# A change to a kernel

A Trainium2 kernel in raw Bass. Each change is traced through the code before it is run; then its result is given, and at the end why.

## The inputs

From the reference program:

~~~python
kernel_name = 'mk_adj_preln_d2_adj_r2_e12f38'
~~~

The reference program's inputs, by name, type and shape:

~~~text
x: float32 [10000, 128]
adj: float32 [10000, 10000]
L0_gnn_item_feat: float32 [10000, 128]
L0_gnn_W_item: float32 [128, 128]
L0_gnn_b_item: float32 [128]
L0_gnn_W_user: float32 [128, 128]
L0_gnn_b_user: float32 [128]
L1_gnn_gcn_w: float32 [128, 128]
L1_gnn_gcn_b: float32 [128]
L1_gnn_ln_g: float32 [128]
L1_gnn_ln_b: float32 [128]
L1_gnn_w_in: float32 [128, 512]
L1_gnn_conv_w: float32 [256, 4]
L1_gnn_conv_b: float32 [256]
L1_gnn_w_xp: float32 [256, 40]
L1_gnn_w_dt: float32 [8, 256]
L1_gnn_b_dt: float32 [256]
L1_gnn_A_log: float32 [256, 16]
L1_gnn_D_skip: float32 [256]
L1_gnn_w_out: float32 [256, 128]
~~~

## The kernel

This version passes the check below. Parts that the changes do not touch are left out, as marked.

~~~python
from contextlib import ExitStack
import concourse.bass as bass
from concourse import mybir
ALU = mybir.AluOpType
ACT = mybir.ActivationFunctionType
F32 = mybir.dt.float32
BF16 = mybir.dt.bfloat16
F32R = mybir.dt.float32r
CONSTS = 7
P = 128
D = 128
NODES = 10000
CW = 512
NC = -(-NODES // CW)
LASTW = NODES - (NC - 1) * CW
FULL = NODES // P
REST = NODES - FULL * P
GT = 3
NG = FULL // GT
RING = 5
FEAT_LOADS = 4
SPLIT = 6
STEPS = 16
NS = 16
DI = 256
HALF = DI // P
RANK = 8
TAPS = 4
EPS = 1e-5
FRONT_ACT = ["h", "square", "lnvar", "rstd", "norm", "norm_hi", "xc0", "xc1", "tap0", "tap1", "z0", "z1",
             "xabs", "xexp", "xln", "xsig", "dt_signed", "bc_hi", "bc_mid",
             "raw0", "abs0", "raw1", "abs1", "dexp", "dln", "zabs", "zexp", "zln", "zsig"]
FRONT_DVE = ["centre", "scaled", "norm_lo", "conv0", "conv1", "conv2", "conv3", "conv4", "conv5", "xmin",
             "dt_pair", "bc_rest", "bc_low", "one_e", "dt", "zmin"]
FRONT_POOL = ["u", "lost", "log", "dtu", "gate"]
FRONT_PE = ["gcn", "mean", "var", "xc0", "xc1", "z0", "z1", "dbc", "dt0", "dt1"]
class Count:
    def __init__(self, i, a, b):
        self.i, self.a, self.b = i, a, b
    def __add__(self, n):
        return Count(self.i, self.a, self.b + n)
    def __sub__(self, n):
        return Count(self.i, self.a, self.b - n)
    def __mul__(self, n):
        return Count(self.i, self.a * n, self.b * n)
def val(c):
    if isinstance(c, Count):
        assert c.b > 0, "a wait that isn't above zero in the first turn"
        return c.i * c.a + c.b if c.b else c.i * c.a
    return c
def act_at(c, name):
    return c * len(FRONT_ACT) + FRONT_ACT.index(name) + 1
def dve_at(c, name):
    return c * len(FRONT_DVE) + FRONT_DVE.index(name) + 1
def pool_at(c, name):
    return c * len(FRONT_POOL) + FRONT_POOL.index(name) + 1
def pe_at(c, name):
    return c * len(FRONT_PE) + FRONT_PE.index(name) + 1
def known(c, least):
    return c is not None and (not isinstance(c, int) or c >= least)
def row_tiles(w):
    return [(r, min(P, w - r * P)) for r in range(-(-w // P))]
def row_parts(w):
    whole, rest = divmod(w, P)
    return [(P, 0, whole)] + ([(rest, whole, whole + 1)] if rest else [])
def gnn_mamba(nc, adj_main, adj_last, adj_rest, x, featT, w_itemT, b_item, w_userT, b_user,
              gcn_w, gcn_b, ln_g, ln_b, w_in, conv_w, conv_b, w_xp, w_dt4, dt_rule, b_dt, A_log, D_skip, w_out, out):
    with ExitStack() as ctx:
        sbuf_start = nc.sbuf_base
        def sem(name):
            return ctx.enter_context(nc.semaphore(name))
        x1_dram = nc.dram_tensor("x1_dram", (NODES, D), F32, kind="Internal").ap()
        ctx.enter_context(nc.sbuf_tensor("all_sbuf", [P, (nc.sbuf_usable_end - nc.sbuf_base) // 4 - 32], F32))
        top = {"both": -(-sbuf_start // 32) * 32}
        def place(where, name, shape, dt=F32):
            size = 2 if dt == BF16 else 4
            for n in shape[1:]:
                size *= n
            t = nc.alloc_sbuf_tensor_at(name, shape, dt, offset=top[where])
            top[where] += -(-size // 32) * 32
            assert top[where] <= nc.sbuf_usable_end, (name, top[where] - nc.sbuf_usable_end)
            return t
        def both(name, shape, dt=F32):
            return place("both", name, shape, dt)
        adjb = both("adjb", [P, RING + 1, GT, CW])
        adjr = both("adjr", [REST, 2, CW])
        node_h = both("node_h", [P, (FULL + 1) * D])
        ident = both("ident", [P, P])
        mean_w = both("mean_w", [P, P])
        gcn_w_s = both("gcn_w_s", [P, D])
        w_in_hi = both("w_in_hi", [P, 2 * DI], F32R)
        w_in_lo = both("w_in_lo", [P, 2 * DI], F32R)
# ... lines 93 to 119 left out
        def rows4(name):
            return place("layer0", name, [P, CW])
# ... lines 122 to 125 left out
        aggT = agg_w[:, :]
        item_raw = [agg_w, x1_w]
        w_in_raw = user_w
        small_raw = userT
        w_itemT_s = place("layer0", "w_itemT_s", [P, D])
        w_userT_s = place("layer0", "w_userT_s", [P, D])
        bias_b = place("layer0", "bias_b", [P, 2, D])
        def pair(name):
            return place("layer1", name, [P, HALF, CW])
        pick = place("layer1", "pick", [P, 2 * NS, P], BF16)
        u = [pair(f"u{k}") for k in range(2)]
        dt = [pair(f"dt{k}") for k in range(2)]
        dtu = [pair(f"dtu{k}") for k in range(2)]
        gate = [pair(f"gate{k}") for k in range(2)]
        ta, tb, gh = pair("ta"), pair("tb"), pair("gh")
        g_s, h_s = gh[:, 0, :], gh[:, 1, :]
        norm_hi = place("layer1", "norm_hi", [P, CW], F32R)
        norm_lo = place("layer1", "norm_lo", [P, CW], F32R)
        parts = [place("layer1", f"parts{k}", [P, CW], BF16) for k in range(2)]
        rest_s = place("layer1", "rest_s", [P, CW])
        dt_pair = place("layer1", "dt_pair", [4 * RANK, CW], F32R)
        x1_in = place("layer1", "x1_in", [P, CW])[:, :].rearrange("p (r d) -> p r d", d=D)
        xc = place("layer1", "xc", [P, HALF, CW + TAPS - 1])
        decay = [pair(f"decay{k}") for k in range(2)]
        drive = [pair(f"drive{k}") for k in range(4)]
        hist = [pair(f"hist{k}") for k in range(2)]
        ysum = [pair(f"ysum{k}") for k in range(2)]
        def bank(name):
            return ctx.enter_context(nc.psum_tensor(name, [P, CW], F32))
        acc = [bank(f"acc{i}") for i in range(2)]
# ... lines 156 to 165 left out
        item_kept = sem("item_kept")
        item_split = sem("item_split")
        slot_in = [sem(f"adj_in{i}") for i in range(RING + 1)]
        rest_in = sem("rest_in")
        group_used = sem("group_used")
        tile_used = sem("tile_used")
        adj_hi_ready = sem("adj_hi_ready")
        adj_split = sem("adj_split")
        item_hi_ready = sem("item_hi_ready")
        item_rest_ready = sem("item_rest_ready")
        w_in_raw_in = sem("w_in_raw_in")
        weights_hi = sem("weights_hi")
        weights_lo = sem("weights_lo")
        pick_cleared = sem("pick_cleared")
        pick_ready = sem("pick_ready")
        acc_full = sem("acc_full")
        acc_read = sem("acc_read")
        x_loaded = sem("x_loaded")
        user_bn = sem("user_bn")
# ... lines 185 to 199 left out
        node_ready = sem("node_ready")
# ... lines 201 to 203 left out
        front_act = sem("front_act")
        front_dve = sem("front_dve")
# ... lines 206 to 224 left out
        def width(c):
            return LASTW if isinstance(c, int) and c == NC - 1 else CW
        def slot_of(g):
            return (g % RING, g // RING) if g < NG - 1 else (RING, 0)
        TURNS = [(NG - 1) // RING] * RING + [1]
        def rounds(fori, one_round):
            def at(f):
                one_round(*[k if 0 <= k < NC else None for k in (f + 1, f, f - 1, f - 2)], f % 2)
            for f in range(-1, 4):
                at(f)
            with fori(0, (NC - 6) // 2) as i:
                for k in range(2):
                    one_round(Count(i, 2, 5 + k), Count(i, 2, 4 + k), Count(i, 2, 3 + k), Count(i, 2, 2 + k), k)
            for f in range(NC - 2, NC + 2):
                at(f)
        def chunks0(fori, one_chunk):
            for c in range(3):
                one_chunk(c, c % 2)
            with fori(0, (NC - 4) // 2) as i:
                one_chunk(Count(i, 2, 3), 1)
                one_chunk(Count(i, 2, 4), 0)
            one_chunk(NC - 1, (NC - 1) % 2)
        item_banks = b_all + c_all
        def items_at(g, all_so_far):
            return [k for k in range(NC) if (4 * k // GT <= g if all_so_far else 4 * k // GT == g)]
        def scan_index(s, f, n):
            return (s, n) if n < NS else (f, n - NS)
        def settled(engine):
            engine.wait_ge(consts, CONSTS)
        @block.sync
        def _(sp):
            def load_feat(k):
                cut = NC // FEAT_LOADS * 4 * P
                e = min((k + 1) * cut, NODES)
                sp.dma_start(node_h[:, k * cut:e], featT[:, k * cut:e]).then_inc(feat_in[k], 16)
            sp.dma_start(w_itemT_s[:, :], w_itemT).then_inc(weights_in, 16)
            load_feat(0)
            sp.dma_start(small_raw[0:1, DI:DI + D], b_item.rearrange("(a n) -> a n", a=1)).then_inc(weights_in, 16)
            sp.dma_start(small_raw[0:1, DI + D:DI + 2 * D], b_user.rearrange("(a n) -> a n", a=1)).then_inc(weights_in, 16)
            sp.dma_start(w_userT_s[:, :], w_userT).then_inc(weights_in, 16)
            sp.dma_start(small_raw[0:4 * RANK, 0:DI], w_dt4).then_inc(weights_in, 16)
            sp.dma_start(dt_rule_c[:, :], dt_rule).then_inc(weights_in, 16)
            sp.dma_start(w_in_raw[:, :], w_in).then_inc(w_in_raw_in, 16)
# ... lines 268 to 305 left out
            def chunk0(c, par):
                for g in range(NG):
                    if not known(c, 1) and g in (1, 6, 13):
                        load_feat((0, 1, 6, 13).index(g))
                    load_adj(0, c, g, par)
                    if g == 18 and known(c, 1):
                        store_x1(c - 1)
                    if g == 0:
                        load_x(c, par)
# ... lines 315 to 343 left out
            def store_out(t, par):
                sp.wait_ge(out_ready, val(t + 1))
                w = width(t)
                if w == CW:
                    sp.dma_start(out[bass.ds(val(t * CW), CW), :].rearrange("(r p) d -> p r d", p=P), x1_in
                                 ).then_inc(out_stored, 16)
                else:
                    whole = w // P * P
                    sp.dma_start(out[t * CW:t * CW + whole, :].rearrange("(r p) d -> p r d", p=P),
                                 x1_in[:, 0:w // P, :]).then_inc(out_stored, 16)
                    sp.dma_start(out[t * CW + whole:NODES, :], x1_in[0:w - whole, w // P, :]
                                 ).then_inc(out_stored, 16)
            def one_round(a, f, s, t, par):
                for g in range(NG):
                    if a is not None:
                        load_adj(1, a, g, 1 - par)
                    if t is not None and g == 2:
                        load_x1(t, par)
                    if t is not None and g == 18:
                        store_out(t, par)
                    if f is None and s is None and t is None and g == 16:
                        store_x1(NC - 1)
                        sp.wait_ge(x1_stored, (NC + 1) * 16)
# ... lines 367 to 369 left out
        def _(pool):
# ... lines 371 to 379 left out
            for k in range(NC):
                n_ = min(4, FULL - 4 * k)
                at_ = slice(4 * k * D, (4 * k + n_) * D)
                pool.wait_ge(item_hi_ready, k + 1)
                nc.gpsimd.tensor_tensor(item_lo[:, at_], item_raw[k % 2][:, 0:n_ * D], item_hi[:, at_].bitcast(F32),
                                        ALU.subtract).then_inc(item_split, 1)
            ld = [(gcn_w_s[:, :], gcn_w),
                  (w_out_s[:, :, :], w_out.rearrange("(h p) d -> p h d", p=P)),
# ... lines 388 to 398 left out
            for dst, src in ld:
                pool.dma_start(dst, src).then_inc(weights1_in, 16)
            def add_up(s, n, par):
                if s is None or n == 0:
                    return
                pool.wait_ge(weighed, val(s * NS + (n + 1)))
                if n > 1:
                    pool.wait_ge(summed, val(s * (NS - 1) + (n - 1)))
                w = width(s)
                y = ysum[par][:, :, 0:w]
                nc.gpsimd.tensor_tensor(y, y, drive[n % 4][:, :, 0:w], ALU.add).then_inc(summed, 1)
            def one_round(a, f, s, t, par):
                if f is None and s is None and t is None:
                    pool.wait_ge(acc_full, NC)
                    nc.gpsimd.memset(pick[:, :, :], 0.0).then_inc(pick_cleared, 1)
                    for k in range(3):
                        pool.wait_ge(pick_cleared, k + 1)
                        nc.gpsimd.affine_select(out=pick[:, :, :], in_=pick[:, :, :], compare_op=ALU.not_equal,
                                                fill=1.0, base=-32 * (k + 1), pattern=[[-1, 2 * NS], [0, P]],
                                                channel_multiplier=1).then_inc(pick_cleared if k < 2 else pick_ready, 1)
                for n in range(STEPS):
                    if n == 0:
                        add_up(t, NS - 1, par)
                    elif f is None or n not in (8, 12, 14):
                        add_up(s, n - 1, 1 - par)
                    if t is not None and n == 3:
                        pool.wait_ge(skip_added, val(t * 2 + 2))
                        pool.wait_ge(front_pool, val(pool_at(t, "gate")))
                        w = width(t)
                        y = ysum[par][:, :, 0:w]
                        nc.gpsimd.tensor_tensor(y, y, gate[par][:, :, 0:w], ALU.mult).then_inc(gated, 1)
                    if f is None:
                        continue
                    w = width(f)
                    if n == 8:
                        pool.wait_ge(front_act, val(act_at(f, "xsig")))
                        nc.gpsimd.tensor_tensor(u[par][:, :, 0:w], u[par][:, :, 0:w], ta[:, :, 0:w],
                                                ALU.mult).then_inc(front_pool, 1)
                        add_up(s, n - 1, 1 - par)
                    if n == 12:
                        pool.wait_ge(front_dve, val(dve_at(f, "one_e")))
                        pool.wait_ge(front_act, val(act_at(f, "dln")))
                        nc.gpsimd.tensor_tensor(gh[:, :, 0:w], ta[:, :, 0:w], gh[:, :, 0:w],
                                                ALU.subtract).then_inc(front_pool, 1)
                        pool.wait_ge(front_pool, val(pool_at(f, "lost")))
                        nc.gpsimd.tensor_tensor(tb[:, :, 0:w], tb[:, :, 0:w], gh[:, :, 0:w],
                                                ALU.add).then_inc(front_pool, 1)
                        add_up(s, n - 1, 1 - par)
                    if n == 14:
                        pool.wait_ge(front_dve, val(dve_at(f, "dt")))
                        if known(f, 2):
                            pool.wait_ge(drive_ready, val((f - 1) * NS))
                        nc.gpsimd.tensor_tensor(dtu[par][:, :, 0:w], dt[par][:, :, 0:w], u[par][:, :, 0:w],
                                                ALU.mult).then_inc(front_pool, 1)
                        add_up(s, n - 1, 1 - par)
                    if n == 15:
                        pool.wait_ge(front_act, val(act_at(f, "zsig")))
                        nc.gpsimd.tensor_tensor(gate[par][:, :, 0:w], gate[par][:, :, 0:w], ta[:, :, 0:w],
                                                ALU.mult).then_inc(front_pool, 1)
            rounds(pool.Fori, one_round)
        @block.scalar
        def _(act):
# ... lines 461 to 468 left out
            def item_part1(k):
                n_ = min(4, FULL - 4 * k)
                act.wait_ge(item_kept, k + 1)
                nc.scalar.activation(item_hi[:, 4 * k * D:(4 * k + n_) * D], item_raw[k % 2][:, 0:n_ * D],
                                     ACT.Copy).then_inc(item_hi_ready, 1)
            def take_lnv(k, w, stat, count):
                act.wait_ge(stat, val(count))
                for rows, a, b in row_parts(w):
                    ins = nc.scalar.activation(lnv[0:rows, k, a:b], moments[0:rows, k, a:b, 1], ACT.Ln,
                                               bias=eps_c[0:rows, :])
                return ins
            def take_rstd(k, w, lnv_done, count):
                act.wait_ge(lnv_done, val(count))
                for rows, a, b in row_parts(w):
                    ins = nc.scalar.activation(rstd4[0:rows, k, a:b], lnv[0:rows, k, a:b], ACT.Exp, scale=-0.5)
                return ins
            def normed(k, w, src, shift_done, count, write):
                act.wait_ge(shift_done, val(count))
                for r, rows in row_tiles(w):
                    ins = nc.scalar.activation(write(r, rows), src[0:rows, r, :], ACT.Relu,
                                               bias=nmr4[0:rows, k, r:r + 1], scale=rstd4[0:rows, k, r:r + 1])
                return ins
            def keep_acc(c, cc, par, dst):
                w = width(c)
                act.wait_ge(acc_full, val(cc + 1))
                return nc.scalar.activation(dst[:, 0:w], acc[par][:, 0:w], ACT.Copy)
            def node_rows(c):
                node = node_h[:, :].rearrange("p (t d) -> p t d", d=D)
                if isinstance(c, int):
                    write = lambda r, rows: node[0:rows, c * 4 + r, :]
                else:
                    write = lambda r, rows: node_h[0:rows, bass.ds(val(c * CW + r * D), D)]
                normed(1, width(c), x1_s, x1_shift, c + 1, write).then_inc(node_ready, 1)
            def split_hi(c, g, w):
                slot, turn = slot_of(g)
                act.wait_ge(slot_in[slot], val((c * TURNS[slot] + turn + 1) * 16))
                for j in range(GT):
                    t = g * GT + j
                    if t >= SPLIT or known(c, 1):
                        act.wait_ge(tile_used, val(c * FULL + t - SPLIT + 1))
                    nc.scalar.activation(adj_hi[:, t % SPLIT, 0:w], adjb[:, slot, j, 0:w], ACT.Copy
                                         ).then_inc(adj_hi_ready, 1)
            def chunk0(c, par):
                w = width(c)
                for g in range(NG):
# ... lines 514 to 534 left out
                    if g == 17:
                        if known(c, 1):
                            act.wait_ge(rows_done, val(c))
                        act.wait_ge(userT_done, val(c + 1))
                        nc.scalar.activation(userT[:, 0:w], misc[1][:, 0:w], ACT.Copy).then_inc(userT_kept, 1)
                    if known(c, 1) and g == 19:
                        node_rows(c - 1)
# ... lines 542 to 546 left out
            def decays(c, m, par):
                if c is None:
                    return
                if m == 0:
                    act.wait_ge(front_dve, val(dve_at(c, "dt")))
                if m >= 2 or known(c, 1):
                    act.wait_ge(scanned, val(c * NS + (m - 1)))
                w = width(c)
                for h in range(HALF):
                    ins = nc.scalar.activation(decay[m % 2][:, h, 0:w], dt[par][:, h, 0:w], ACT.Exp,
                                               scale=Aneg_c[:, h, m:m + 1])
                ins.then_inc(decay_ready, 1)
            def keep_state(c, m):
                if c is None:
                    return
                act.wait_ge(scanned, val(c * NS + (m + 1)))
                w = width(c)
                nc.scalar.activation(state[:, m, :], hist[m % 2][:, :, w - 1], ACT.Copy).then_inc(state_kept, 1)
            def one_round(a, f, s, t, par):
                if f is None and s is None and t is None:
                    act.wait_ge(rows_done, NC - 1)
                    keep_acc(NC - 1, NC - 1, (NC - 1) % 2, aggT).then_inc(acc_read, 1)
                    take_lnv(1, LASTW, x1_stat, NC).then_inc(x1_lnv, 1)
                    take_rstd(1, LASTW, x1_lnv, NC).then_inc(x1_rstd, 1)
                    node_rows(NC - 1)
                    return
                for n in range(STEPS):
                    c, m = scan_index(s, f, n + 1)
                    if n + 1 < NS:
                        decays(c, m, 1 - par)
                    c, m = (t, NS - 1) if n == 0 else (s, n - 1)
                    keep_state(c, m)
                    if f is None:
                        continue
                    w = width(f)
                    if n == 0:
                        if known(f, 1):
# ... lines 584 to 589 left out
                    if n == 2:
                        act.wait_ge(front_dve, val(dve_at(f, "centre")))
                        nc.scalar.activation(g_s[:, 0:w], h_s[:, 0:w], ACT.Square).then_inc(front_act, 1)
                    if n == 3:
# ... lines 594 to 598 left out
                    if n == 4:
                        act.wait_ge(front_dve, val(dve_at(f, "scaled")))
                        nc.scalar.activation(h_s[:, 0:w], h_s[:, 0:w], ACT.Identity, bias=ln_b_c[:, :],
                                             scale=ln_g_c[:, :]).then_inc(front_act, 1)
                        act.wait_ge(front_act, val(act_at(f, "norm")))
                        nc.scalar.activation(norm_hi[:, 0:w], h_s[:, 0:w], ACT.Copy).then_inc(front_act, 1)
                    if n == 5:
                        for h in range(HALF):
# ... lines 607 to 674 left out
        def _(dve):
# ... lines 676 to 696 left out
            def stat_ops(k, w, src):
                for r, rows in row_tiles(w):
                    ins = nc.vector.bn_stats(stats[0:rows, k, r, :], src[0:rows, r, :])
                return ins
            def aggr_ops(k, w):
                for r, rows in row_tiles(w):
                    ins = nc.vector.bn_aggr(moments[0:rows, k, r, :], stats[0:rows, k, r, :])
                return ins
            def shift_ops(k, w):
                for rows, a, b in row_parts(w):
                    ins = nc.vector.scalar_tensor_tensor(out=nmr4[0:rows, k, a:b], in0=moments[0:rows, k, a:b, 0],
                                                         scalar=-1.0, in1=rstd4[0:rows, k, a:b],
                                                         op0=ALU.mult, op1=ALU.mult)
                return ins
            def rows_bias(c):
                dve.wait_ge(rows_done, val(c + 1))
                if known(c, 1):
                    dve.wait_ge(x1_stored, val(c * 16))
                    dve.wait_ge(node_ready, val(c))
                m = misc[0][:, :].rearrange("p (r d) -> p r d", d=D)
                for rows, a, b in row_parts(width(c)):
                    ins = nc.vector.tensor_tensor(x1_s[0:rows, a:b, :], m[0:rows, a:b, :],
                                                  bias_b[0:rows, 1:2, :].broadcast_to([rows, b - a, D]), ALU.add)
                ins.then_inc(rows_biased, 1)
            def rows_x1(c, par):
                dve.wait_ge(rows_biased, val(c + 1))
                for rows, a, b in row_parts(width(c)):
                    ins = nc.vector.scalar_tensor_tensor(out=x1_s[0:rows, a:b, :], in0=x1_s[0:rows, a:b, :],
                                                         scalar=0.0, in1=x_in[par][0:rows, a:b, :],
                                                         op0=ALU.max, op1=ALU.add)
                ins.then_inc(x1_ready, 1)
            def rows_stats(c):
                dve.wait_ge(x1_ready, val(c + 1))
                stat_ops(1, width(c), x1_s).then_inc(x1_bn, 1)
            def rows_moments(c):
                settled(dve)
                dve.wait_ge(x1_bn, val(c + 1))
                aggr_ops(1, width(c)).then_inc(x1_stat, 1)
            def rows_shift(c):
                dve.wait_ge(x1_rstd, val(c + 1))
                shift_ops(1, width(c)).then_inc(x1_shift, 1)
            def split_lo(c, g, w):
                slot, _ = slot_of(g)
                for j in range(GT):
                    t = g * GT + j
                    dve.wait_ge(adj_hi_ready, val(c * FULL + t + 1))
                    nc.vector.tensor_tensor(adj_lo[:, t % SPLIT, 0:w], adjb[:, slot, j, 0:w],
                                            adj_hi[:, t % SPLIT, 0:w].bitcast(F32), ALU.subtract
                                            ).then_inc(adj_split, 1)
# ... lines 746 to 776 left out
            def drives(c, m, par):
                if c is None:
                    return
                dve.wait_ge(b_spread, val(c * NS + (m + 1)))
                if m == 0:
                    dve.wait_ge(front_pool, val(pool_at(c, "dtu")))
                if m >= 4 or known(c, 1):
                    dve.wait_ge(scanned, val(c * NS + (m - 3)))
                if m >= 5:
                    dve.wait_ge(summed, val(c * (NS - 1) + (m - 4)))
                elif m < 4 and known(c, 1):
                    dve.wait_ge(summed, val((c - 1) * (NS - 1) + (m + 12)))
                w = width(c)
                nc.vector.tensor_tensor(drive[m % 4][:, :, 0:w], dtu[par][:, :, 0:w],
                                        b_all[m % 2][:, None, 0:w].broadcast_to([P, HALF, w]),
                                        ALU.mult).then_inc(drive_ready, 1)
            def scans(c, m):
                if c is None:
                    return
                w = width(c)
                dve.wait_ge(decay_ready, val(c * NS + (m + 1)))
                dve.wait_ge(drive_ready, val(c * NS + (m + 1)))
                if m >= 2 or known(c, 1):
                    dve.wait_ge(weighed, val(c * NS + (m - 1)))
                    dve.wait_ge(state_kept, val(c * NS + (m - 1)))
                for h in range(HALF):
                    ins = nc.vector.tensor_tensor_scan(hist[m % 2][:, h, 0:w], decay[m % 2][:, h, 0:w],
                                                       drive[m % 4][:, h, 0:w], state[:, m, h:h + 1],
                                                       ALU.mult, ALU.add)
                ins.then_inc(scanned, 1)
# ... lines 807 to 813 left out
                if m == 0:
                    dst = ysum[par]
                    if known(c, 2):
                        dve.wait_ge(projected, val(c - 1))
                nc.vector.tensor_tensor(dst[:, :, 0:w], hist[m % 2][:, :, 0:w],
                                        c_all[m % 2][:, None, 0:w].broadcast_to([P, HALF, w]),
                                        ALU.mult).then_inc(weighed, 1)
            def one_round(a, f, s, t, par):
                if f is None and s is None and t is None:
                    rows_bias(NC - 1)
                    rows_x1(NC - 1, (NC - 1) % 2)
                    rows_stats(NC - 1)
                    rows_moments(NC - 1)
                    rows_shift(NC - 1)
                    dve.wait_ge(node_ready, NC)
                    nc.vector.memset(xc[:, :, 0:TAPS - 1], 0.0).then_inc(conv_tail, 1)
                    dve.wait_ge(x1_stored, (NC + 1) * 16)
                    return
                for n in range(STEPS):
                    if n + 1 < NS:
                        drives(s, n + 1, 1 - par)
                    scans(s, n)
                    if n == 0:
                        weighs(t, NS - 1, par)
                    else:
                        weighs(s, n - 1, 1 - par)
                    if t is not None and n == 2:
                        w = width(t)
                        dve.wait_ge(summed, val((t + 1) * (NS - 1)))
# ... lines 843 to 858 left out
                    if n == 2:
                        dve.wait_ge(front_pe, val(pe_at(f, "mean")))
                        nc.vector.tensor_tensor(h_s[:, 0:w], h_s[:, 0:w], misc[1][:, 0:w],
                                                ALU.subtract).then_inc(front_dve, 1)
                    if n == 3:
                        dve.wait_ge(front_act, val(act_at(f, "rstd")))
                        nc.vector.tensor_tensor(h_s[:, 0:w], h_s[:, 0:w], g_s[:, 0:w],
                                                ALU.mult).then_inc(front_dve, 1)
                    if n == 4:
                        dve.wait_ge(front_act, val(act_at(f, "norm_hi")))
                        nc.vector.tensor_tensor(norm_lo[:, 0:w], h_s[:, 0:w], norm_hi[:, 0:w].bitcast(F32),
                                                ALU.subtract).then_inc(front_dve, 1)
                    if n == 6:
                        dve.wait_ge(front_act, val(act_at(f, "tap1")))
                        for k in range(TAPS - 1):
                            for h in range(HALF):
                                j = k * HALF + h
                                if j >= HALF:
                                    dve.wait_ge(front_dve, val(dve_at(f, f"conv{j - HALF}")))
                                nc.vector.scalar_tensor_tensor(
                                    out=u[par][:, h, 0:w], in0=xc[:, h, k:k + w], scalar=conv_w_c[:, h, k:k + 1],
                                    in1=u[par][:, h, 0:w], op0=ALU.mult, op1=ALU.add).then_inc(front_dve, 1)
                        dve.wait_ge(front_dve, val(dve_at(f, "conv5")))
                        nc.vector.tensor_copy(xc[:, :, 0:TAPS - 1], xc[:, :, w:w + TAPS - 1]).then_inc(conv_tail, 1)
                    if n in (8, 15):
                        x_, src = ("x", u) if n == 8 else ("z", gate)
                        dve.wait_ge(front_act, val(act_at(f, x_ + "ln")))
                        nc.vector.scalar_tensor_tensor(out=ta[:, :, 0:w], in0=src[par][:, :, 0:w], scalar=0.0,
                                                       in1=ta[:, :, 0:w], op0=ALU.min,
                                                       op1=ALU.subtract).then_inc(front_dve, 1)
                    if n == 10:
                        dve.wait_ge(front_act, val(act_at(f, "bc_hi")))
                        nc.vector.scalar_tensor_tensor(out=dt_pair[:, 0:w], in0=misc[0][0:4 * RANK, 0:w],
                                                       scalar=dt_rule_c[:, 0:1], in1=rest_s[0:4 * RANK, 0:w],
                                                       op0=ALU.mult, op1=ALU.add).then_inc(front_dve, 1)
                        nc.vector.tensor_tensor(rest_s[64:128, 0:w], misc[0][64:128, 0:w], parts[par][64:128, 0:w],
                                                ALU.subtract).then_inc(front_dve, 1)
                    if n == 11:
                        dve.wait_ge(front_act, val(act_at(f, "bc_mid")))
                        nc.vector.tensor_tensor(parts[par][96:128, 0:w], rest_s[96:128, 0:w], parts[par][96:128, 0:w],
                                                ALU.subtract).then_inc(front_dve, 1)
                        dve.wait_ge(front_act, val(act_at(f, "dexp")))
                        nc.vector.tensor_scalar(gh[:, :, 0:w], ta[:, :, 0:w], 1.0, -1.0, ALU.add,
                                                ALU.add).then_inc(front_dve, 1)
                    if n == 13:
                        dve.wait_ge(front_pool, val(pool_at(f, "log")))
                        nc.vector.scalar_tensor_tensor(out=dt[par][:, :, 0:w], in0=dt[par][:, :, 0:w], scalar=0.0,
                                                       in1=tb[:, :, 0:w], op0=ALU.max,
                                                       op1=ALU.add).then_inc(front_dve, 1)
                    if n == STEPS - 1:
                        drives(f, 0, par)
            rounds(dve.Fori, one_round)
        @block.tensor
        def _(pe):
# ... lines 913 to 920 left out
            def item_products(k):
                pe.wait_ge(feat_in[k // (NC // FEAT_LOADS)], 16)
                if k >= 4:
                    pe.wait_ge(item_kept, k - 3)
                for t in range(4 * k, min(4 * k + 4, FULL + 1)):
                    rows = P if t < FULL else REST
                    ins = nc.tensor.matmul(item_banks[k % 4][0:rows, (t % 4) * D:(t % 4 + 1) * D],
                                           node_h[:, t * P:t * P + rows], w_itemT_s[:, :], start=True, stop=True)
                ins.then_inc(item_done, 1)
            for k in range(3):
                item_products(k)
            def products(layer, c, par, step):
# ... lines 933 to 936 left out
                for t in range(FULL * step // STEPS, FULL * (step + 1) // STEPS):
# ... lines 938 to 940 left out
                    if layer == 0:
                        if isinstance(c, int) and c == 0 and t % 4 == 0:
                            if t // 4 + 3 < NC:
                                item_products(t // 4 + 3)
                            pe.wait_ge(item_split, t // 4 + 1)
                        pe.wait_ge(adj_split, val(cc * FULL + t + 1))
                        hi, lo = adj_hi[:, t % SPLIT, 0:w], adj_lo[:, t % SPLIT, 0:w]
                        nc.tensor.matmul(acc[par][:, 0:w], item_lo[:, cols], hi, start=(t == 0), stop=False)
                        nc.tensor.matmul(acc[par][:, 0:w], item_hi[:, cols], lo, start=False, stop=False)
                        ins = nc.tensor.matmul(acc[par][:, 0:w], item_hi[:, cols], hi, start=False, stop=False)
                        ins.then_inc(tile_used, 1)
                    else:
                        if j == 0:
                            pe.wait_ge(slot_in[slot], val((cc * TURNS[slot] + turn + 1) * 16))
                            if isinstance(c, int) and c == 0:
                                pe.wait_ge(node_ready, ((g + 1) * GT - 1) // 4 + 1)
                        ins = nc.tensor.matmul(acc[par][:, 0:w], node_h[:, cols], adjb[:, slot, j, 0:w],
                                               start=(t == 0), stop=False)
                        if j == GT - 1:
                            ins.then_inc(group_used, 1)
                if step == STEPS - 1:
                    if layer == 0 and isinstance(c, int) and c == 0:
                        pe.wait_ge(item_rest_ready, 1)
                    pe.wait_ge(rest_in, val((cc + 1) * 16))
                    if layer == 1 and isinstance(c, int) and c == 0:
                        pe.wait_ge(node_ready, NC)
                    rest = item_rest[:, :] if layer == 0 else node_h[0:REST, FULL * D:(FULL + 1) * D]
                    nc.tensor.matmul(acc[par][:, 0:w], rest, adjr[:, par, 0:w],
                                     start=False, stop=True).then_inc(acc_full, 1)
            def turn_rows(c, par):
                w = width(c)
                pe.wait_ge(acc_read, val(c + 1))
                pe.wait_ge(userT_kept, val(c + 1))
                if known(c, 1):
                    pe.wait_ge(rows_biased, val(c))
                for r, rows in row_tiles(w):
                    o = misc[0][0:rows, r * D:(r + 1) * D]
                    nc.tensor.matmul(o, aggT[:, r * P:r * P + rows], ident[:, :], start=True, stop=False)
                    ins = nc.tensor.matmul(o, userT[:, r * P:r * P + rows], w_userT_s[:, :], start=False,
                                           stop=True)
                ins.then_inc(rows_done, 1)
# ... lines 982 to 994 left out
                        ins.then_inc(userT_done, 1)
            chunks0(pe.Fori, chunk0)
            def in_product(q, w):
                o, cols = misc[q % HALF][:, 0:w], slice(q * P, (q + 1) * P)
                nc.tensor.matmul(o, w_in_lo[:, cols], norm_hi[:, 0:w], start=True, stop=False)
                nc.tensor.matmul(o, w_in_hi[:, cols], norm_lo[:, 0:w], start=False, stop=False)
                return nc.tensor.matmul(o, w_in_hi[:, cols], norm_hi[:, 0:w], start=False, stop=True)
            def spread(c, m, dst, sel, par, done):
                w = width(c)
                nc.tensor.matmul(dst[m % 2][:, 0:w], pick[:, sel + m, :], parts[par][:, 0:w], start=True,
                                 stop=True).then_inc(done, 1)
            def one_round(a, f, s, t, par):
                for n in range(STEPS):
                    if s is not None:
                        if n >= 2 or known(s, 1):
                            pe.wait_ge(weighed, val(s * NS + (n - 1)))
                        spread(s, n, c_all, NS, 1 - par, c_spread)
                    c, m = scan_index(s, f, n + 2)
                    if c is not None and not (n + 2 >= NS and f is None):
                        if m == 0:
                            pe.wait_ge(front_dve, val(dve_at(c, "bc_low")))
                            if not known(c, 1):
                                pe.wait_ge(pick_ready, 1)
# ... lines 1018 to 1079 left out
_INS = ["adj_main", "adj_last", "adj_rest", "x", "featT", "w_itemT", "b_item", "w_userT", "b_user", "gcn_w", "gcn_b",
# ... lines 1081 to 1085 left out
    top = FULL * P
# ... lines 1087 to 1104 left out
def kernel(**inputs):
    import concourse.bacc as bacc
    from concourse.bass_utils import run_bass_kernel_spmd
    nc = bacc.Bacc("TRN2", target_bir_lowering=False, num_devices=1)
    arrays = laid_out(inputs)
    args = [nc.dram_tensor(f"in_{k}", arrays[k].shape, F32, kind="ExternalInput").ap() for k in _INS]
    out = nc.dram_tensor("out_rows", (NODES, D), F32, kind="ExternalOutput").ap()
    gnn_mamba(nc, *args, out)
    r = run_bass_kernel_spmd(nc, [{f"in_{k}": arrays[k] for k in _INS}], core_ids=[0])
    return r.results[0]["out_rows"]
~~~

## The check

Each version is built for the chip and then run in the instruction-level simulator with its race detector on. The run must end, and the outputs must be finite and agree with the reference within bounds. A version can fail by a data race, a semaphore race, a deadlock, NaN or inf, wrong values, a read of memory that it has not written, or a refusal by the build. The simulator fills memory that was never written with NaN and refuses most reads of bytes that still belong to an earlier tile.

## Change 1, to the kernel above

~~~diff
--- before.py
+++ after.py
@@ -20,6 +20,9 @@
 RING = 5
 FEAT_LOADS = 4
 SPLIT = 6
+SPLIT1 = list(range(2, NG, 3))
+BY_DVE = SPLIT1[1::4]
+BY_POOL = [g for g in SPLIT1 if g not in BY_DVE]
 STEPS = 16
 NS = 16
 DI = 256
@@ -72,14 +75,18 @@
         x1_dram = nc.dram_tensor("x1_dram", (NODES, D), F32, kind="Internal").ap()
         ctx.enter_context(nc.sbuf_tensor("all_sbuf", [P, (nc.sbuf_usable_end - nc.sbuf_base) // 4 - 32], F32))
         top = {"both": -(-sbuf_start // 32) * 32}
+        start = {}
         def place(where, name, shape, dt=F32):
             size = 2 if dt == BF16 else 4
             for n in shape[1:]:
                 size *= n
+            start[name] = top[where]
             t = nc.alloc_sbuf_tensor_at(name, shape, dt, offset=top[where])
             top[where] += -(-size // 32) * 32
             assert top[where] <= nc.sbuf_usable_end, (name, top[where] - nc.sbuf_usable_end)
             return t
+        def over(other, skip, name, shape, dt):
+            return nc.alloc_sbuf_tensor_at(name, shape, dt, offset=start[other] + skip)
         def both(name, shape, dt=F32):
             return place("both", name, shape, dt)
         adjb = both("adjb", [P, RING + 1, GT, CW])
@@ -132,18 +139,23 @@
         bias_b = place("layer0", "bias_b", [P, 2, D])
         def pair(name):
             return place("layer1", name, [P, HALF, CW])
-        pick = place("layer1", "pick", [P, 2 * NS, P], BF16)
+        pick = place("layer1", "pick", [P, 2 * NS], BF16)
+        node_hi = place("layer1", "node_hi", [P, len(SPLIT1), GT * D], F32R)
+        node_lo = over("node_h", 0, "node_lo", [P, (FULL + 1) * D], F32R)
+        adj1_hi = place("layer1", "adj1_hi", [P, 2, GT, CW], F32R)
+        adj1_lo = over("adjb", 0, "adj1_lo", [P, RING + 1, GT, CW], F32R)
         u = [pair(f"u{k}") for k in range(2)]
         dt = [pair(f"dt{k}") for k in range(2)]
         dtu = [pair(f"dtu{k}") for k in range(2)]
         gate = [pair(f"gate{k}") for k in range(2)]
         ta, tb, gh = pair("ta"), pair("tb"), pair("gh")
+        half_bytes = 4 * CW
         g_s, h_s = gh[:, 0, :], gh[:, 1, :]
-        norm_hi = place("layer1", "norm_hi", [P, CW], F32R)
-        norm_lo = place("layer1", "norm_lo", [P, CW], F32R)
+        norm_hi = over("tb", 0, "norm_hi", [P, CW], F32R)
+        norm_lo = over("tb", half_bytes, "norm_lo", [P, CW], F32R)
         parts = [place("layer1", f"parts{k}", [P, CW], BF16) for k in range(2)]
-        rest_s = place("layer1", "rest_s", [P, CW])
-        dt_pair = place("layer1", "dt_pair", [4 * RANK, CW], F32R)
+        rest_s = over("gh", 0, "rest_s", [P, CW], F32)
+        dt_pair = over("gh", half_bytes, "dt_pair", [4 * RANK, CW], F32R)
         x1_in = place("layer1", "x1_in", [P, CW])[:, :].rearrange("p (r d) -> p r d", d=D)
         xc = place("layer1", "xc", [P, HALF, CW + TAPS - 1])
         decay = [pair(f"decay{k}") for k in range(2)]
@@ -172,6 +184,11 @@
         adj_hi_ready = sem("adj_hi_ready")
         adj_split = sem("adj_split")
         item_hi_ready = sem("item_hi_ready")
+        node_hi_ready = sem("node_hi_ready")
+        node_split = sem("node_split")
+        adj1_hi_ready = sem("adj1_hi_ready")
+        adj1_split_dve = sem("adj1_split_dve")
+        adj1_split_pool = sem("adj1_split_pool")
         item_rest_ready = sem("item_rest_ready")
         w_in_raw_in = sem("w_in_raw_in")
         weights_hi = sem("weights_hi")
@@ -244,6 +261,19 @@
                 one_chunk(Count(i, 2, 3), 1)
                 one_chunk(Count(i, 2, 4), 0)
             one_chunk(NC - 1, (NC - 1) % 2)
+        def split_steps(n):
+            return [g for g in SPLIT1 if max(g * GT * STEPS // FULL - 1, 0) == n]
+        def second_part1(engine, compute, a, n, mine, done):
+            if a is None:
+                return
+            w = width(a)
+            for g in split_steps(n):
+                if g in mine:
+                    engine.wait_ge(adj1_hi_ready, val(a * len(SPLIT1) + (SPLIT1.index(g) + 1)))
+                    slot, _ = slot_of(g)
+                    compute.tensor_tensor(adj1_lo[:, slot, :, 0:w], adjb[:, slot, :, 0:w],
+                                          adj1_hi[:, SPLIT1.index(g) % 2, :, 0:w].bitcast(F32), ALU.subtract
+                                          ).then_inc(done, 1)
         item_banks = b_all + c_all
         def items_at(g, all_so_far):
             return [k for k in range(NC) if (4 * k // GT <= g if all_so_far else 4 * k // GT == g)]
@@ -410,13 +440,14 @@
             def one_round(a, f, s, t, par):
                 if f is None and s is None and t is None:
                     pool.wait_ge(acc_full, NC)
-                    nc.gpsimd.memset(pick[:, :, :], 0.0).then_inc(pick_cleared, 1)
+                    nc.gpsimd.memset(pick[:, :], 0.0).then_inc(pick_cleared, 1)
                     for k in range(3):
                         pool.wait_ge(pick_cleared, k + 1)
-                        nc.gpsimd.affine_select(out=pick[:, :, :], in_=pick[:, :, :], compare_op=ALU.not_equal,
-                                                fill=1.0, base=-32 * (k + 1), pattern=[[-1, 2 * NS], [0, P]],
+                        nc.gpsimd.affine_select(out=pick[:, :], in_=pick[:, :], compare_op=ALU.not_equal,
+                                                fill=1.0, base=-32 * (k + 1), pattern=[[-1, 2 * NS]],
                                                 channel_multiplier=1).then_inc(pick_cleared if k < 2 else pick_ready, 1)
                 for n in range(STEPS):
+                    second_part1(pool, nc.gpsimd, a, n, BY_POOL, adj1_split_pool)
                     if n == 0:
                         add_up(t, NS - 1, par)
                     elif f is None or n not in (8, 12, 14):
@@ -562,15 +593,39 @@
                 act.wait_ge(scanned, val(c * NS + (m + 1)))
                 w = width(c)
                 nc.scalar.activation(state[:, m, :], hist[m % 2][:, :, w - 1], ACT.Copy).then_inc(state_kept, 1)
+            def first_part1(a, n):
+                if a is None:
+                    return
+                w = width(a)
+                for g in split_steps(n):
+                    k = SPLIT1.index(g)
+                    slot, turn = slot_of(g)
+                    act.wait_ge(slot_in[slot], val(((a + NC) * TURNS[slot] + (turn + 1)) * 16)
+                                if isinstance(a, Count) else ((a + NC) * TURNS[slot] + turn + 1) * 16)
+                    if k >= 2:
+                        act.wait_ge(group_used, val(a * NG + (SPLIT1[k - 2] + 1)))
+                    elif known(a, 1):
+                        act.wait_ge(group_used, val((a - 1) * NG + (SPLIT1[k - 2] + 1)))
+                    nc.scalar.activation(adj1_hi[:, k % 2, :, 0:w], adjb[:, slot, :, 0:w], ACT.Copy
+                                         ).then_inc(adj1_hi_ready, 1)
             def one_round(a, f, s, t, par):
                 if f is None and s is None and t is None:
                     act.wait_ge(rows_done, NC - 1)
                     keep_acc(NC - 1, NC - 1, (NC - 1) % 2, aggT).then_inc(acc_read, 1)
+                    for k, g in enumerate(SPLIT1):
+                        act.wait_ge(node_ready, ((g + 1) * GT - 1) // 4 + 1)
+                        nc.scalar.activation(node_hi[:, k, :], node_h[:, g * GT * D:(g + 1) * GT * D], ACT.Copy
+                                             ).then_inc(node_hi_ready, 1)
+                    for n in range(2):
+                        first_part1(a, n)
                     take_lnv(1, LASTW, x1_stat, NC).then_inc(x1_lnv, 1)
                     take_rstd(1, LASTW, x1_lnv, NC).then_inc(x1_rstd, 1)
                     node_rows(NC - 1)
+                    for n in range(2, STEPS):
+                        first_part1(a, n)
                     return
                 for n in range(STEPS):
+                    first_part1(a, n)
                     c, m = scan_index(s, f, n + 1)
                     if n + 1 < NS:
                         decays(c, m, 1 - par)
@@ -820,6 +875,13 @@
                                         ALU.mult).then_inc(weighed, 1)
             def one_round(a, f, s, t, par):
                 if f is None and s is None and t is None:
+                    for k, g in enumerate(SPLIT1):
+                        cols = slice(g * GT * D, (g + 1) * GT * D)
+                        dve.wait_ge(node_hi_ready, k + 1)
+                        nc.vector.tensor_tensor(node_lo[:, cols], node_h[:, cols], node_hi[:, k, :].bitcast(F32),
+                                                ALU.subtract).then_inc(node_split, 1)
+                    for n in range(2):
+                        second_part1(dve, nc.vector, a, n, BY_DVE, adj1_split_dve)
                     rows_bias(NC - 1)
                     rows_x1(NC - 1, (NC - 1) % 2)
                     rows_stats(NC - 1)
@@ -827,9 +889,12 @@
                     rows_shift(NC - 1)
                     dve.wait_ge(node_ready, NC)
                     nc.vector.memset(xc[:, :, 0:TAPS - 1], 0.0).then_inc(conv_tail, 1)
+                    for n in range(2, STEPS):
+                        second_part1(dve, nc.vector, a, n, BY_DVE, adj1_split_dve)
                     dve.wait_ge(x1_stored, (NC + 1) * 16)
                     return
                 for n in range(STEPS):
+                    second_part1(dve, nc.vector, a, n, BY_DVE, adj1_split_dve)
                     if n + 1 < NS:
                         drives(s, n + 1, 1 - par)
                     scans(s, n)
@@ -897,6 +962,7 @@
                         dve.wait_ge(front_act, val(act_at(f, "bc_mid")))
                         nc.vector.tensor_tensor(parts[par][96:128, 0:w], rest_s[96:128, 0:w], parts[par][96:128, 0:w],
                                                 ALU.subtract).then_inc(front_dve, 1)
+                        dve.wait_ge(front_dve, val(dve_at(f, "bc_low")))
                         dve.wait_ge(front_act, val(act_at(f, "dexp")))
                         nc.vector.tensor_scalar(gh[:, :, 0:w], ta[:, :, 0:w], 1.0, -1.0, ALU.add,
                                                 ALU.add).then_inc(front_dve, 1)
@@ -949,6 +1015,22 @@
                         nc.tensor.matmul(acc[par][:, 0:w], item_hi[:, cols], lo, start=False, stop=False)
                         ins = nc.tensor.matmul(acc[par][:, 0:w], item_hi[:, cols], hi, start=False, stop=False)
                         ins.then_inc(tile_used, 1)
+                    elif g in SPLIT1:
+                        k = SPLIT1.index(g)
+                        if j == 0:
+                            if g in BY_DVE:
+                                pe.wait_ge(adj1_split_dve, val(c * len(BY_DVE) + (BY_DVE.index(g) + 1)))
+                            else:
+                                pe.wait_ge(adj1_split_pool, val(c * len(BY_POOL) + (BY_POOL.index(g) + 1)))
+                            if isinstance(c, int) and c == 0:
+                                pe.wait_ge(node_split, k + 1)
+                        hi, lo = adj1_hi[:, k % 2, j, 0:w], adj1_lo[:, slot, j, 0:w]
+                        feat_hi = node_hi[:, k, j * D:(j + 1) * D]
+                        nc.tensor.matmul(acc[par][:, 0:w], node_lo[:, cols], hi, start=False, stop=False)
+                        nc.tensor.matmul(acc[par][:, 0:w], feat_hi, lo, start=False, stop=False)
+                        ins = nc.tensor.matmul(acc[par][:, 0:w], feat_hi, hi, start=False, stop=False)
+                        if j == GT - 1:
+                            ins.then_inc(group_used, 1)
                     else:
                         if j == 0:
                             pe.wait_ge(slot_in[slot], val((cc * TURNS[slot] + turn + 1) * 16))
@@ -1001,7 +1083,7 @@
                 return nc.tensor.matmul(o, w_in_hi[:, cols], norm_hi[:, 0:w], start=False, stop=True)
             def spread(c, m, dst, sel, par, done):
                 w = width(c)
-                nc.tensor.matmul(dst[m % 2][:, 0:w], pick[:, sel + m, :], parts[par][:, 0:w], start=True,
+                nc.tensor.matmul(dst[m % 2][:, 0:w], pick[:, sel + m:sel + m + 1].broadcast_to([P, P]), parts[par][:, 0:w], start=True,
                                  stop=True).then_inc(done, 1)
             def one_round(a, f, s, t, par):
                 for n in range(STEPS):
~~~

### Trace

1. Hunks in order.
 - Constants `SPLIT1`, `BY_DVE`, `BY_POOL`; `start`, `over`.
 - Layout: `pick` shrinks to [P, 32]; `node_hi`, `adj1_hi` are new; `node_lo` lies over `node_h`, `adj1_lo` over `adjb`, `norm_hi`/`norm_lo` over `tb`, `rest_s`/`dt_pair` over `gh`.
 - Five semaphores; `split_steps`, `second_part1`.
 - Pool: 2-D `pick` fill, split call per step.
 - ACT: `first_part1`, `node_hi` copies, calls in both kinds of round.
 - DVE: `node_lo`, split calls, one new wait on `bc_low` before `one_e`.
 - PE: three matmuls for split groups; `spread` reads `pick` by broadcast.

2. Numbers. FULL = 78, REST = 16, NC = 20, LASTW = 272, NG = 26. `SPLIT1` = [2,5,8,11,14,17,20,23]; `BY_DVE` = [5,17]; `BY_POOL` = [2,8,11,14,20,23]. `max(g*48//78 - 1, 0)` gives steps 0,2,3,5,7,9,11,13, so each group is met exactly once and in order.

3. Space. The layer1 part grows by 12288 + 12288 + 64 and loses 8192 + 4096 + 2048 + 2048, net 8256 bytes. Printed layer1: 21 pairs of 4096 = 86016, `parts` 2048, `x1_in` 2048, `xc` 4128, the new three 24640, in all 118880. Printed "both": 36864 + 4096 + 40448 + 1536 + 4096 = 87040. That sums to 205920, about 7072 under 208 KiB, with lines 93 to 119 unprinted. The total cannot be formed; the small constants have to fit there.

4. Are `node_hi` and `adj1_hi` written over live layer0 data? With `pick` they occupy the first 24640 bytes of layer1. ACT writes them after `keep_acc(NC - 1, ...)`, which waits `acc_full` 20; all item and adjacency products have then completed. Old `pick` covered 8192 of these bytes under the same `acc_full` wait. Which layer0 tensor lies at bytes 8192 to 24640 is left out; the danger would be `x1_w`, `agg_w`, `userT`, `x_in`, `w_userT_s` or `bias_b`, still used by chunk 19. Two item parts of about 39936 bytes each must exist in layer0, and the four-row buffers are defined by `rows4` after that hidden block. Not decided by printed lines.

5. Node split. ACT waits `((g+1)*3-1)//4+1`: 3 for g = 2, 18 for g = 23. By chunk 19, `node_rows(18)` has brought `node_ready` to 19. `node_rows(NC-1)` writes tiles 76 and up, and group 23 ends at tile 71. DVE waits `node_hi_ready` k+1, then subtracts in place: same addresses, same element size, so element by element it is safe. PE waits `node_split` k+1 for c = 0. Layer 1 reads split columns only as `node_lo`/`node_hi`; other groups keep `node_h`.

6. Adjacency high part. The slot wait is `((a+20)*TURNS+turn+1)*16`. For g = 5, a = 0: slot 0, turn 1, (100+2)*16 = 1632, equal to the former PE value with cc = c+20. For a Count, `+`, `*`, `+`, `*` are all defined. Reuse of `adj1_hi[k%2]`: k = 2 waits group 2, k = 7 waits group 17. For k = 0 and 1 with a >= 1 the index is negative: `SPLIT1[-2]` = 20 gives (a-1)*26+21, `SPLIT1[-1]` = 23 gives +24. Eight entries is even, so those are the same buffers. `group_used` is raised by the last matmul of each split group too, keeping 26 per chunk; matmuls complete in program order according to the Trainium skill's TensorE page.

7. Low part in `adjb`. ACT's read of the slot completes before `adj1_hi_ready`; DVE or Pool waits a*8+k+1. PE waits c*2+index or c*6+index on a semaphore with one producer each, so no other increment can fill the count. PE no longer waits `slot_in` for these groups, but ACT does and the split follows. `load_adj` is left out; refill of the slot was tied to `group_used`, whose count per chunk has not moved.

8. Deadlock in steady rounds? Group 23: ACT step 13 waits group 17, whose last tile 53 is PE step 11 (tiles 53 to 57). Group 20: step 11 waits group 14, tile 44, PE step 9. Group 17: step 9 waits group 11, tile 35, PE step 7. Group 8: step 3 waits group 2, tile 8, PE step 1. Each gap is two steps. PE step 11 spreads m = 13, which needs drives at DVE step 10. DVE's groups 5 and 17 need ACT at the tops of steps 2 and 9, and the printed ACT waits in steps 1 and 8 are on work of those steps or earlier. No cycle in the printed lines.

9. First round (a = 0). ACT gives `acc_read`, then `node_hi`, then group 2, without DVE. DVE's `node_lo` needs only ACT; its n = 0,1 calls contain no group, so `rows_bias(19)` follows. ACT's `take_lnv` then gets `x1_stat` 20. Groups 5 onward come after `node_rows(19)` on ACT and after `node_ready` 20 on DVE. SP stores chunk 19 at g = 16, whose slot needs group 11 used; DVE does all its splits before waiting `x1_stored` 336. Closed by the placement of the `range(2, STEPS)` loop ahead of that wait.

10. `norm_hi`/`norm_lo` over `tb`. Last use of `tb` in round f is DVE `dt`. In the next turn ACT writes `norm_hi` after front_dve `scaled`, a later count, and `norm_lo` waits `norm_hi`. In the other direction `dln` fills `tb` (Pool's `log` reads it after `dln`), and in `FRONT_ACT` that comes after the `z1` copy, which consumes the last in_product. The exact lines are left out, but the order list puts `z1` before every x, raw and d entry.

11. `rest_s`/`dt_pair` over `gh`. `g_s` ends at `scaled`, `h_s` at `norm_lo`. `dt_pair` is written at n = 10 after `bc_hi`, long after both. `one_e` overwrites both halves: ACT's read of `rest_s` is covered by `bc_mid`, PE's reads of `dt_pair` by `dexp` (after raw1), and DVE's own reads and writes by the added `bc_low` wait. The Trainium skill's VectorE page warns that the DRAIN does not cover same-engine dependences through memory; the explicit wait answers it. ACT's next `h` had to wait for Pool's `log` on `gh` already.

12. `pick`. `affine_select` sets column j where p - j - 32(k+1) = 0, independent of the removed dimension, so repeating one column 128 times gives the same stationary matrix. A step of 0 lies inside the range the TensorE page gives for fast weight load. Values are unchanged.

13. Operands. In each new matmul both sides are F32R, and each tile was written under its F32R name by a rounding op; Pool already writes `item_lo` in the same way. Split groups use start=False, and t = 0 is in unsplit group 0, so bits in the bank are cleared first. hi·hi + hi·lo + lo·hi only omits lo·lo. Width 272 in chunk 19 is sliced everywhere.

14. Weighing. No printed line yields a failure. The riskiest access is ACT's early write of `node_hi`/`adj1_hi` over layer0 space, closed by `act.wait_ge(acc_full, ...)` if item data lies there; next is the space total. In-place overlays are closed by `bc_low`, `scaled` and `group_used`. The forecast is a pass.

Verdict before the run: it passes the check (chance of passing: 83 in 100).

### Result

The version passed the check.

## Why change 1 passed

A near version failed with a data race:

~~~text
RaceCondition: Single-core race (core 0)
WRITE(gh_107) without proper synchronization with prior op READ(rest_s_112) which is DVE instruction #2010, but this WRITE is only synchronized with DVE instructions through #2009.
Prior Instruction I-7477 : DVE TensorTensor wait:S[front_act]>=19 out=[dt.bfloat16@parts0_110_set+49152:[[512, 32], [1, 512]]] in=[dt.float32@rest_s_112_set+49152:[[512, 32], [1, 512]], dt.bfloat16@parts0_110_set+49152:[[512, 32], [1, 512]]] op=AluOpType.subtract  update:S[front_dve]++1
[cut]
~~~

From that version to this one:

~~~diff
--- before.py
+++ after.py
@@ -963,4 +963,5 @@
                         nc.vector.tensor_tensor(parts[par][96:128, 0:w], rest_s[96:128, 0:w], parts[par][96:128, 0:w],
                                                 ALU.subtract).then_inc(front_dve, 1)
+                        dve.wait_ge(front_dve, val(dve_at(f, "bc_low")))
                         dve.wait_ge(front_act, val(act_at(f, "dexp")))
                         nc.vector.tensor_scalar(gh[:, :, 0:w], ta[:, :, 0:w], 1.0, -1.0, ALU.add,
~~~

The most easily broken place is the new overlay `rest_s = over("gh", 0, ...)`. Its last DVE read is the `bc_low` subtract of `rest_s[96:128, 0:w]`, and the next DVE write is `one_e` into `gh[:, :, 0:w]`, which covers the same bytes. Between them, `front_act` reaching `dexp` orders ACT and, judging by the name lists since those lines are left out, PE through the dt products, but it does not cover `bc_low`.

The near version lacks only `dve.wait_ge(front_dve, val(dve_at(f, "bc_low")))`. Its message names exactly this pair: `WRITE(gh_107)` against `READ(rest_s_112)`, I-7477, DVE #2010, with synchronization only through #2009. The prior instruction's wait, `front_act` >= 19, is `bc_mid` at c = 0 (index 18 plus 1), so it is `bc_low`. In the kernel before the change, `rest_s` had its own bytes, so `one_e` touched nothing `bc_low` read.

The deciding rule comes from the message: on DVE, a write after an earlier instruction's read of the same bytes needs a wait or an explicit drain covering that read. The Trainium skill's VectorE page measures only read-after-write without a semaphore, so whether this write-after-read harms a chip is not run.

The trace in hindsight. The forecast was right. Step 11 decided it: it named the added `bc_low` wait as covering DVE's own read before `one_e`. One claim there is false: the page "warns that the DRAIN does not cover same-engine dependences through memory"; the page says this of read-after-write only, and this pair is write-after-read. The counts of steps 2, 3, 5, 6 and 8 recompute as stated. Step 7 drops a one: PE waits for `c * len(BY_DVE) + (BY_DVE.index(g) + 1)`, and likewise for `BY_POOL`, not for c*2+index or c*6+index. Step 10 says that `z1` comes before every x entry, but `xc0` and `xc1` stand before it in `FRONT_ACT`; it does come before `xabs` and all that follows, `dln` included, which is what the argument needs. Steps 3 and 4 left the space total and the layer0 tensors under `node_hi` and `adj1_hi` open, and step 10 placed `dln` and `z1` from name lists; all rested on left-out lines. The pass settles them for the build and the simulator only.

To carry over. When a buffer is moved over another, list the last access under the old name on every engine, the writer's own included, and check that the first overwrite waits on a count covering each, since another engine's semaphore may not cover a recent access on the writer's own queue.
